# A change to a kernel

A Trainium2 kernel in raw Bass. Each change is traced through the code before it is run; then its result is given, and at the end why.

## The inputs

The reference program's inputs, by name, type and shape:

~~~text
x: float32 [32, 64, 256]
cond_1024: float32 [32, 256]
L0_cond_W: float32 [256, 512]
L0_cond_b: float32 [256]
L0_cond_alpha: float32 [256]
L0_ffn_W_A: float32 [8, 64, 256]
L0_ffn_W_B: float32 [8, 512, 64]
L0_ffn_W_up: float32 [8, 512, 256]
L0_ffn_W_down: float32 [8, 256, 512]
L1_cond_Wx: float32 [256, 256]
L1_cond_Wh: float32 [256, 256]
L1_cond_b: float32 [256]
L1_ffn_w1: float32 [1024, 256]
L1_ffn_w2: float32 [256, 1024]
~~~

## The kernel

This version passes the check below. Parts that the changes do not touch are left out, as marked.

~~~python
import numpy as np
import concourse.bass as bass
from concourse import mybir
from contextlib import ExitStack
F32 = mybir.dt.float32
F16 = mybir.dt.float16
I32 = mybir.dt.int32
ALU = mybir.AluOpType
ACT = mybir.ActivationFunctionType
AXX = mybir.AxisListType.X
P = 128
BATCH, STEPS, D = 32, 64, 256
KT = D // P
E, R, F = 8, 64, 512
FT = F // P
HID = 4 * D
HT = HID // P
NTOK = BATCH * STEPS
TILES = NTOK // P
SPT = P // BATCH
STILES = 2 * NTOK // P + E - 1
FAR = 1000
EARLY = 9
FIRST = 2 * EARLY - E + 1
CAP = NTOK // P
COLS = E * CAP
EARLY_COLS = E * EARLY
# ... lines 28 to 30 left out
def live(t, count=TILES):
    return not isinstance(t, int) or 0 <= t < count
def later(n):
    return not isinstance(n, int) or n >= 1
def adaln_ffn(nc, x_fm, x_tm, h0_fm, w0, biases, alpha, wa, wb, wup, wdn, w1c, w1, w2, out):
# ... lines 36 to 39 left out
    with ctx:
        def sb(name, shape, dt=F32):
            return ctx.enter_context(nc.sbuf_tensor(name, shape, dt))
        def sem(name):
            return ctx.enter_context(nc.semaphore(name))
        ident = sb("ident", [P, P], F16)
        ident_f = sb("ident_f", [P, P])
        ones = sb("ones", [P, P], F16)
        before = sb("before", [P, P], F16)
        onesf = sb("onesf", [P, P])
        iota_slot = sb("iota_slot", [P, P], F16)
        iota_pos = sb("iota_pos", [P, STILES], F16)
        token_id = sb("token_id", [P, TILES])
# ... lines 53 to 69 left out
        stage = [sb(f"stage{i}", [P, 4096]) for i in range(2)]
        rows = stage[1][:, :].rearrange("p (t d) -> p t d", t=TILES)
# ... lines 72 to 74 left out
        wdn_s = sb("wdn_s", [P, 2, FT, E, D], F16)
# ... lines 76 to 81 left out
        h_hi = [sb(f"h_hi{i}", [P, KT, P], F16) for i in range(2)]
# ... lines 83 to 89 stand in the diff
        score = sb("score", [P, E, TILES])
# ... lines 91 to 96 left out
        both = sb("both", [P, E, TILES], F16)
# ... lines 98 to 101 left out
        row_in = sb("row_in", [P, 2, TILES])
        col_of = sb("col_of", [P, 2, TILES])
# ... lines 104 to 119 left out
        diff = sb("diff", [P, TILES])
# ... lines 121 to 127 stand in the diff
        silu, act = (terms[:, c].rearrange("p s k b a -> p (s k b a)") for c in range(2))
        free_w = wrec[:, :, :, :].rearrange("p m k d -> p (m k d)")
# ... lines 130 to 136 stand in the diff
        peak2 = sb("peak2", [P, 4])
# ... lines 138 to 146 left out
        early = [z[:, a, 0:EARLY * P].bitcast(F16).rearrange("p (c t s) -> p c t s", c=2, t=EARLY) for a in range(2)]
# ... lines 148 to 163 stand in the diff
        hg = bank[2][:, 4 * KT * BATCH:5 * KT * BATCH].rearrange("p (k b) -> p k b", k=KT)
        used_7 = [0]
        def part_7(a, b=1):
            first = used_7[0]
            used_7[0] += a * b
            return bank[7][:, first:first + a * b]
        score_p, score2_p, rev_p, pick1_p = (part_7(E, EARLY).rearrange("p (e t) -> p e t", e=E) for _ in range(4))
        rk_p, rk2_p, first_col_p = (part_7(2, EARLY).rearrange("p (c t) -> p c t", c=2) for _ in range(3))
        load_p = part_7(E)
# ... lines 173 to 178 stand in the diff
        s_const = sem("s_const")
# ... lines 180 to 187 left out
        s_restage = [sem(f"s_restage{i}") for i in range(2)]
# ... lines 189 to 193 left out
        s_wts = sem("s_wts")
        s_prep = sem("s_prep")
        s_h0 = sem("s_h0")
        pre_ready = sem("pre_ready")
# ... lines 198 to 207 left out
        gate_mm = sem("gate_mm")
        ga_out = sem("ga_out")
        ga_st = [sem(f"ga_st{i}") for i in range(2)]
        sq_done = sem("sq_done")
# ... lines 212 to 216 left out
        sel_ready = [sem(f"sel_ready{c}") for c in range(2)]
# ... lines 218 to 223 stand in the diff
        s_diff = sem("s_diff")
# ... lines 225 to 228 left out
        position_mm = sem("position_mm")
# ... lines 230 to 237 stand in the diff
        gl_ready = sem("gl_ready")
        g_mm = sem("g_mm")
        u_mm = sem("u_mm")
        silu_r = sem("silu_r")
        act_r = sem("act_r")
# ... lines 243 to 254 left out
        x1_ready = sem("x1_ready")
        x1_hi_r = sem("x1_hi_r")
        x1_split = sem("x1_split")
        x1t_mm = sem("x1t_mm")
        x1t_ready = sem("x1t_ready")
        pre2 = sem("pre2")
        h2_ready = sem("h2_ready")
# ... lines 262 to 278 left out
        s_h0b = sem("s_h0b")
# ... lines 280 to 288 left out
        wst = [stage[0][:, c * KT * HID:(c + 1) * KT * HID] for c in range(2)]
        wq = [w1_q[:, :, :].rearrange("p k n -> p (k n)"), w2_q[:, :, :].rearrange("p k n -> p (k n)")]
        @block.sync
        def _(sp):
# ... lines 293 to 321 left out
            store_gates(TILES - 1, 1)
# ... lines 323 to 329 stand in the diff
                store_y(j, j % 4)
            def store_out(tile, par):
                sp.wait_ge(out_ready, tile + 1)
                sp.dma_start(out[bass.ds(tile * P, P), :], out_sb[par][:, :]).then_inc(out_st[par], 16)
# ... lines 334 to 336 left out
            sp.wait_ge(out_st[0], 16 * TILES // 2)
            sp.wait_ge(out_st[1], 16 * TILES // 2)
        @block.gpsimd
        def _(pool):
            own = [0]
            def then_wait(ins):
                own[0] += 1
                ins.then_inc(s_pool, 1)
                pool.wait_ge(s_pool, own[0])
            zq = TILES // 4
            def high(hi, src):
                return pool.tensor_scalar(hi, src, 1.0, 0.0, ALU.mult, ALU.add)
            def load_staged(n):
                for dst, src in staged[n]:
                    pool.dma_start(dst, src).then_inc(s_restage[n % 2], 16)
            def split_z(tile):
                cols = slice(tile * P, (tile + 1) * P)
                then_wait(high(z_hi[:, :, cols], z[:, :, cols]))
                pool.tensor_tensor(z_lo[:, :, cols], z[:, :, cols], z_hi[:, :, cols], ALU.subtract).then_inc(s_zs, 1)
            pool.memset(ident[:, :], 0.0).then_inc(s_pool, 1)
# ... lines 357 to 362 stand in the diff
                               base=0, pattern=[[-1, P]], channel_multiplier=1)
            pool.affine_select(out=ident[:, :], in_=ident[:, :], compare_op=ALU.not_equal, fill=1.0,
# ... lines 365 to 381 left out
            def split(hi, lo, src):
                then_wait(high(hi, src))
                return pool.tensor_tensor(lo, src, hi, ALU.subtract)
# ... lines 385 to 393 left out
            then_wait(split(wb_s[:, 0], wb_s[:, 1], stage[1][:, :].rearrange("p (e f) -> p e f", e=E)))
            load_staged(3)
            for k in range(KT):
                pool.wait_ge(s_restage[k], 16)
# ... lines 398 to 427 stand in the diff
                                        ).then_inc(gathered[par], 16)
                pool.indirect_dma_start(out=gs[par][:, 0:R], out_offset=None, in_=ga_dram[0:tokens * E, :],
# ... lines 430 to 438 stand in the diff
            pool.wait_ge(ga_st[0], 16 * TILES // 2)
            pool.wait_ge(ga_st[1], 16 * TILES // 2)
            def gather_y(t, par, c, tiles=STILES):
                if c == 0:
                    if live(t - 2):
                        pool.wait_ge(x1_ready, t - 1)
# ... lines 445 to 478 left out
        def _(sc):
# ... lines 480 to 487 left out
            def copy_gates(t, par):
                sc.wait_ge(gate_mm, t + 1)
                if live(t - 2):
                    sc.wait_ge(ga_st[par], 8 * (t - par))
                sc.activation(ga_s[par][:, :], bank[4 + par][:, :], ACT.Copy).then_inc(ga_out, 1)
            def copy_rows(t, par, half):
                if half == 0:
                    sc.wait_ge(rows_t, t + 1)
                    if live(t - 2):
                        sc.wait_ge(rows_st[par], 8 * (t - par))
                sc.activation(hs_out[par][:, half * D:(half + 1) * D], bank[3][:, half * P:(half + 1) * P].bitcast(F16),
                              ACT.Copy).then_inc(rows_out, 1)
            def square(t, par, half):
                if live(t - 1) and squares_of(t) is sq:
                    sc.wait_ge(score_done, 2 * t - 1 + half)
                cols = slice(half * 256, (half + 1) * 256)
                sc.activation(squares_of(t)[:, cols], bank[4 + par][:, cols], ACT.Square).then_inc(sq_done, 1)
            def gate_tile(k, par):
                for s in range(SPT):
                    n = SPT * k + s
                    cols = slice(s * BATCH, (s + 1) * BATCH)
                    sc.wait_ge(pre_ready, n + 1)
                    sc.wait_ge(hl_done, n + 1)
                    sc.activation(gate[:, :, :, 1], fm(par)[:, :, cols], ACT.Sigmoid).then_inc(gate_ready, 1)
                    if live(k - 1) and s in (1, 2):
                        copy_rows(k - 1, 1 - par, s - 1)
                    sc.wait_ge(v_ready, n + 1)
                    sc.activation(h_hi[par][:, :, cols], v[:, :, :, 1], ACT.Tanh).then_inc(hi_ready, 1)
# ... lines 516 to 523 stand in the diff
                sc.activation(terms[:, par, :, :, :, 0], z[:, :, bass.ds(t * P, P)].rearrange("p k (s b) -> p s k b", s=SPT),
# ... lines 525 to 528 left out
            sc.activation(iota_p, iota_slot[:, :], ACT.Copy).then_inc(s_table, 1)
            sc.activation(rev_p, rev_e[:, :, 0:EARLY], ACT.Copy).then_inc(s_table, 1)
# ... lines 531 to 537 left out
            with sc.Fori(2, (TILES - 2) // 2) as i:
                gate_tile(2 * i, 0)
# ... lines 540 to 548 stand in the diff
                    sc.wait_ge(y_st[b], 4 * (j - b))
# ... lines 550 to 556 left out
            def copy_in(j, par):
                sc.wait_ge(xt_mm, j + 1)
                if live(j - 2, STILES):
                    sc.wait_ge(u_mm, j - 1)
                    sc.wait_ge(g_mm, j - 1)
                sc.activation(xt[par][:, :, :, :].rearrange("p a k t -> p (a k t)"), bank[0][:, 0:D].bitcast(F16), ACT.Copy
                              ).then_inc(xt_ready, 1)
                sc.activation(gh_s[par][0:R, :], bank[0][0:R, 2 * P:3 * P], ACT.Copy).then_inc(gh_ready, 1)
            def silu_of(j, par):
                sc.wait_ge(g_mm, j + 1)
                if isinstance(j, int) and j == 0:
                    sc.wait_ge(hl_done, STEPS + 1)
                if live(j - 1, STILES):
                    sc.wait_ge(act_r, j)
# ... lines 571 to 596 stand in the diff
            with sc.Fori(3, (STILES - 3) // 4) as i:
                for q in range(1, 5):
                    expert_tile(4 * i + q, q % 4)
            def copy_x1t(t):
                sc.wait_ge(x1t_mm, t + 1)
# ... lines 602 to 626 left out
            def copy_xqt(t):
                sc.wait_ge(xqt_mm, t + 1)
                sc.activation(xqt[:, :, :], fm16(2, KT), ACT.Copy, bias=-ROUND).then_inc(xqt_ready, 1)
            def tanh_tile(k, par):
                for s in range(SPT):
                    if live(k):
                        n = SPT * k + s
# ... lines 634 to 640 stand in the diff
                        sc.activation(warm[:, 2:3], c_round[:, :], ACT.Gelu)
# ... lines 642 to 667 left out
        def _(pe):
# ... lines 669 to 708 left out
            def gates_of(t, par, first, end):
# ... lines 710 to 717 left out
                if end == 6:
                    ins.then_inc(gate_mm, 1)
            def gate_tile(k, par):
                for s in range(SPT):
                    n = SPT * k + s
                    if later(n):
                        pe.wait_ge(hi_ready, n)
                        recur(par, s, 0, lo_ready, n).then_inc(pre_ready, 1)
# ... lines 726 to 732 stand in the diff
                        z_project(k + 1, 1 - par, s - 2)
# ... lines 734 to 737 left out
                    if isinstance(k, int):
                        if (k, s) == (12, 1):
                            rank_early()
                        if (k, s) == (12, 2):
                            place_of(0, 6)
                        if (k, s) == (13, 3):
                            inverse_early(((0, 0), (0, 1), (0, 2), (0, 3)))
# ... lines 745 to 751 stand in the diff
                mm(o, before[:, :], chosen, start=True, stop=False, skip_group_check=True)
# ... lines 753 to 761 left out
            def rank_early():
                pe.wait_ge(both_ready[0], 1)
                ranks(6, 0, 0, EARLY).then_inc(rank_mm[0], 1)
            def rank_late():
                pe.wait_ge(both_ready[1], 1)
                ranks(1, 1, EARLY, TILES - EARLY).then_inc(rank_mm[1], 1)
            def place_of(c, b):
                pe.wait_ge(avail_ready[c], 1)
                mm(bank[b][:, 129:130], before[:, :], avail[:, c:c + 1], start=True, stop=True).then_inc(place_mm[c], 1)
            def inverse_early(pairs):
                pe.wait_ge(sel_ready[0], 1)
# ... lines 773 to 780 stand in the diff
                pe.wait_ge(sel_ready[1], 1)
                pe.wait_ge(hot_ready[1], n)
                for m in range(n):
                    ins = mm(bank[1][:, 256:384], late[0][:, m % 2, m // 2, :], late[1][:, m % 2, m // 2, :],
                             start=m == 0, stop=m == n - 1)
                ins.then_inc(inv_mm[1], 1)
            def list_of(c, b):
                n = (FIRST, STILES - FIRST)[c]
                pe.wait_ge(inv_ready[c], 1)
                mm(bank[b][:, 132:132 + n], col_e[:, :], sel[:, 0:n], start=True, stop=True)
                mm(bank[b][:, 196:196 + n], inv_s[:, :], sel[:, 0:n], start=True, stop=True).then_inc(list_mm[c], 1)
# ... lines 792 to 808 left out
            def experts():
                packed = pe.snap(word_reg, min_val=0, max_val=E ** 4 - 1)
                found = {}
                def expert(c):
                    if c not in found:
                        found[c] = pe.snap((packed >> 3 * (c + 1)) & (E - 1), min_val=0, max_val=E - 1)
                    return found[c]
                return expert
            parts = ((0, 0), (0, 1), (1, 0))
# ... lines 818 to 831 stand in the diff
                    pe.wait_ge(silu_r, j)
                for part in range(2):
# ... lines 834 to 836 left out
            def up(j, par, kt, e):
# ... lines 838 to 859 left out
            def down(j, e):
# ... lines 861 to 864 left out
                for n, (ft, a, b) in enumerate(todo):
                    if n == 2 * FT:
                        pe.wait_ge(at_lo_r, j + 1)
                    ins = mm(bank[6][:, 0:D], act_t[:, a, ft, :], w_slice(wdn_s, b, ft, e),
# ... lines 869 to 885 stand in the diff
                    down(j - 1, expert(c - 1))
                if live(j + 1, STILES):
                    up(j + 1, 1 - par, 0, expert(c + 1))
            transposed_in(0, 0)
            pe.wait_ge(hi_ready, STEPS)
            gates_of(TILES - 1, 1, 0, 4)
            pe.wait_ge(lo_ready, STEPS)
            gates_of(TILES - 1, 1, 4, 6)
            rows_of(TILES - 1, 1)
            pe.wait_ge(s_wts, 1)
            pe.wait_ge(s_word, 1)
            load_word(0)
# ... lines 898 to 915 stand in the diff
                if m == 6:
# ... lines 917 to 920 left out
                    mm(bank[1][:, 384:384 + COLS], position_of[:, :], ident[:, :], start=True, stop=True
                       ).then_inc(position_mm, 1)
            with pe.Fori(7, (STILES - 5) // 2) as i:
# ... lines 924 to 940 stand in the diff
            def x1_project(t, par, ft):
                if ft == 0:
# ... lines 943 to 980 left out
            def tanh_tile(k, par):
                for s in range(SPT):
                    if live(k):
                        n = SPT * k + s
                        if later(n):
                            pe.wait_ge(h2_ready, n)
# ... lines 987 to 989 left out
                    if isinstance(k, int) and (k, s) == (0, 0):
# ... lines 991 to 997 stand in the diff
# ... lines 998 to 1031 left out
        def _(dve):
            ve = nc.vector
            own = [0]
            def link(ins):
                own[0] += 1
                ins.then_inc(s_prep, 1)
                dve.wait_ge(s_prep, own[0])
# ... lines 1039 to 1041 left out
            ve.memset(c_inv127[:, :], 1.0 / 127.0)
# ... lines 1043 to 1049 stand in the diff
            link(ve.memset(leak[:, :, :], 1.0))
# ... lines 1051 to 1061 left out
            last = slice(P - BATCH, P)
# ... lines 1063 to 1084 left out
            def gate_tile(k, par):
                for s in range(SPT):
# ... lines 1087 to 1093 left out
                    if isinstance(k, int):
# ... lines 1095 to 1106 left out
                        if (k, s) in hot_after_scan:
# ... lines 1108 to 1113 stand in the diff
                    nxt = terms[:, par, s + 1] if s + 1 < SPT else terms[:, 1 - par, 0]
# ... lines 1115 to 1135 left out
            def sum_squares(t, half):
                dve.wait_ge(sq_done, 2 * t + half + 1)
                es = slice(half * E // 2, (half + 1) * E // 2)
                of = score if isinstance(t, int) and t >= EARLY else score_p
                ve.tensor_reduce(by_token(of[:, es, bass.ds(t, 1)]),
                                 squares_of(t)[:, half * 256:(half + 1) * 256].rearrange("p (a e r) -> p a e r", a=1, r=R),
                                 AXX, ALU.add).then_inc(score_done, 1)
# ... lines 1143 to 1147 left out
            def largest(c, of, n):
                src, rev = tables(c, of)
                link(ve.tensor_reduce(top[:, c, of], by_token(src), AXX, ALU.max))
                link(ve.tensor_tensor(rt_a[:, :, of], src, top[:, c:c + 1, of].broadcast_to([P, E, n]), ALU.is_equal))
            def lowest_index(c, of):
                src, rev = tables(c, of)
                link(ve.tensor_tensor(rt_b[:, :, of], rt_a[:, :, of], rev, ALU.mult))
                link(ve.tensor_reduce(best[:, c, of], by_token(rt_b[:, :, of]), AXX, ALU.max))
            def choose(c, of, n):
                src, rev = tables(c, of)
                chosen = best[:, c:c + 1, of].broadcast_to([P, E, n])
                if of is ea and c == 1:
                    ve.tensor_tensor(pick1_p[:, :, :], rev, chosen, ALU.is_equal)
                link(ve.tensor_tensor(pick[:, c, :, of], rev, chosen, ALU.is_equal))
            def without_first(of):
                to = tables(1, of)[0]
                link(ve.scalar_tensor_tensor(to, pick[:, 0, :, of], -BIG, tables(0, of)[0], ALU.mult, ALU.add))
# ... lines 1165 to 1219 left out
            def hots_late(first, end):
                for n in range(first, end):
                    c, t = n % 2, n // 2
                    of = EARLY + t
                    ve.tensor_scalar(late[0][:, c, t, :], iota_slot[:, :], col_of[:, c, of:of + 1], None, ALU.is_equal)
                    ve.tensor_scalar(late[1][:, c, t, :], iota_slot[:, :], row_in[:, c, of:of + 1],
                                     token_id[:, of:of + 1], ALU.is_equal, ALU.mult).then_inc(hot_ready[1], 1)
            def pick_late(c):
                largest(c, la, late_n)
                lowest_index(c, la)
                choose(c, la, late_n)
                if c == 0:
                    without_first(la)
# ... lines 1233 to 1289 left out
            def look_up(first, end):
                for t in range(first, end):
                    for c in range(2):
                        ins = ve.scalar_tensor_tensor(products[:, t - first, c], iota_slot[:, :], col_of[:, c, t:t + 1], position_all[:, :],
# ... lines 1294 to 1302 left out
            def root_step():
                link(ve.reciprocal(root_q[:, :, :], root[:, :, :]))
                link(ve.tensor_tensor(root_q[:, :, :], root_q[:, :, :], top[:, :, :], ALU.mult))
                link(ve.tensor_tensor(root[:, :, :], root[:, :, :], root_q[:, :, :], ALU.add))
                link(ve.tensor_scalar(root[:, :, :], root[:, :, :], 0.5, None, ALU.mult))
            def mix_difference():
                ve.tensor_tensor(diff[:, :], root[:, 0, :], root[:, 1, :], ALU.subtract).then_inc(s_diff, 1)
# ... lines 1310 to 1314 left out
            def gates_low(j, par):
                dve.wait_ge(gh_ready, j + 1)
                ve.tensor_tensor(gh_s[par][R:P, :], bank[0][0:R, 2 * P:3 * P], gh_s[par][0:R, :], ALU.subtract
                                 ).then_inc(gl_ready, 1)
            def act_low(j, par):
# ... lines 1320 to 1326 stand in the diff
                    dve.wait_ge(silu_r, j + 1)
                    dve.wait_ge(u_mm, j + 1)
# ... lines 1329 to 1381 stand in the diff
            expert_tile(13, 1)
# ... lines 1383 to 1394 left out
            for m in range(8):
                expert_tile(16 + m, m % 2)
                c, cols = m // 4, quarter[m % 4]
# ... lines 1398 to 1405 left out
            def row_of(t):
                return rows[:, bass.ds(t, 1), :].rearrange("p a d -> p (a d)")
            def combine_first(t, par):
                dve.wait_ge(c_gath[par], 16 * (t - par) + 32)
                if isinstance(t, int) and live(t - 1):
                    dve.wait_ge(x1_ready, t)
                ve.scalar_tensor_tensor(xa[:, :], ya[par][:, :], mixw[:, 0, bass.ds(t, 1)], row_of(t),
                                        ALU.mult, ALU.add).then_inc(c_xa, 1)
            def combine_second(t, par):
# ... lines 1415 to 1445 stand in the diff
                ve.tensor_reduce(peak[:, 0:1], bank[2][:, 0:D], AXX, ALU.max,
# ... lines 1447 to 1475 left out
            def tanh_tile(k, par):
                early = isinstance(k, int) and k < 2
                for s in range(SPT):
                    if live(k):
# ... lines 1480 to 1494 stand in the diff
                        if live(k - 1):
                            scale_input(k - 1, 1 - par)
                        if early:
# ... lines 1498 to 1511 stand in the diff
                            combine_second(k + 3, 1 - par)
                    if s == 3:
# ... lines 1514 to 1516 left out
                            scale_hidden(k - 2)
# ... lines 1518 to 1523 stand in the diff
                tanh_tile(2 * i, 0)
# ... lines 1525 to 1555 left out
~~~

## The check

Each version is built for the chip and then run in the instruction-level simulator with its race detector on. The run must end, and the outputs must be finite and agree with the reference within bounds. A version can fail by a data race, a semaphore race, a deadlock, NaN or inf, wrong values, a read of memory that it has not written, or a refusal by the build. The simulator fills memory that was never written with NaN and refuses most reads of bytes that still belong to an earlier tile.

## Change 1, to the kernel above

~~~diff
--- before.py
+++ after.py
@@ -83,7 +83,6 @@
         h_lo = [sb(f"h_lo{i}", [P, KT, P], F16) for i in range(2)]
         warm = sb("warm", [P, 3])
         h0 = sb("h0", [P, KT, BATCH])
-        h32 = sb("h32", [P, KT, BATCH])
         hs_out = [sb(f"hs_out{i}", [P, 2 * D], F16) for i in range(2)]
         ga_s = [sb(f"ga_s{i}", [P, E * R]) for i in range(2)]
         sq = sb("sq", [P, E * R])
@@ -121,7 +120,7 @@
         mixw = sb("mixw", [P, 2, TILES])
         idx = [sb(f"idx{i}", [P, 2], I32) for i in range(2)]
         xs = [sb(f"xs{i}", [P, 2 * D], F16) for i in range(2)]
-        gs = [sb(f"gs{i}", [P, 2 * R]) for i in range(2)]
+        gs = [sb(f"gs{i}", [P, 2 * R]) for i in range(4)]
         xt = [sb(f"xt{i}", [P, 2, KT, P], F16) for i in range(2)]
         gh_s = [sb(f"gh_s{i}", [P, P], F16) for i in range(2)]
         terms = sb("terms", [P, 2, SPT, KT, BATCH, 2])
@@ -130,7 +129,8 @@
         act_s = free_w[:, 0:F].bitcast(F16).rearrange("p (a f) -> p a f", a=2)
         act_t = free_w[:, F:2 * F].bitcast(F16).rearrange("p (a k t) -> p a k t", a=2, k=FT)
         xa = free_w[:, 2 * F:2 * F + D]
-        x1_s = free_w[:, 2 * F + D:2 * F + 2 * D].bitcast(F16).rearrange("p (a d) -> p a d", a=2)
+        x1_s = [free_w[:, 2 * F + D:2 * F + 2 * D].bitcast(F16).rearrange("p (a d) -> p a d", a=2),
+                sq[:, 0:D].bitcast(F16).rearrange("p (a d) -> p a d", a=2)]
         x1t = free_w[:, 2 * F + 2 * D:2 * F + 3 * D].bitcast(F16).rearrange("p (a k t) -> p a k t", a=2, k=KT)
         peak = sb("peak", [P, 4])
         deq1 = [sb(f"deq1{i}", [P, 1]) for i in range(2)]
@@ -148,16 +148,17 @@
         late = [free[:, a * (TILES - EARLY) * P:(a + 1) * (TILES - EARLY) * P].bitcast(F16
                      ).rearrange("p (c t s) -> p c t s", c=2, t=TILES - EARLY) for a in range(2)]
         free_hi = z_hi[:, :, :].rearrange("p k t -> p (k t)").bitcast(F32)
+        xs += [free_hi[:, c * D:(c + 1) * D].bitcast(F16) for c in range(2)]
         hid = [free_hi[:, c * HID:(c + 1) * HID] for c in range(2)]
         free_lo = z_lo[:, :, :].rearrange("p k t -> p (k t)").bitcast(F32)
         hq = free[:, 3 * n_oh + n_oh // 2:4 * n_oh].bitcast(F16)
         hqt = free[:, 2 * n_oh:2 * n_oh + n_oh // 2].bitcast(F16).rearrange("p (k t) -> p k t", k=HT)
-        last_sq = free_lo[:, 2 * D:2 * D + E * R]
+        last_sq = {TILES - 2: free_lo[:, 4 * D:4 * D + E * R], TILES - 1: free_lo[:, 2 * D:2 * D + E * R]}
         ya, yb, out_sb = ([free_lo[:, (2 * b + c) * D:(2 * b + c + 1) * D] for c in range(2)]
                           for b in (1, 2, 3))
         y_sb = [free_lo[:, c * D:(c + 1) * D] for c in (0, 1, 6, 7)]
         def squares_of(t):
-            return last_sq if isinstance(t, int) and t == TILES - 1 else sq
+            return last_sq.get(t, sq) if isinstance(t, int) else sq
         bank = [ctx.enter_context(nc.psum_tensor(f"bank{i}", [P, 512], F32)) for i in range(8)]
         gate = bank[2][:, 0:2 * KT * BATCH].rearrange("p (k b a) -> p k b a", k=KT, a=2)
         v = bank[2][:, 2 * KT * BATCH:4 * KT * BATCH].rearrange("p (k b a) -> p k b a", k=KT, a=2)
@@ -173,6 +174,9 @@
         iota_p = part_7(P)
         def fm(b, n=KT):
             return bank[b][:, 0:n * P].rearrange("p (k t) -> p k t", k=n)
+        def state(k, s):
+            b = 3 if s else 2 if isinstance(k, int) and k == 0 else 6
+            return bank[b][:, D:D + KT * BATCH].rearrange("p (k b) -> p k b", k=KT)
         def fm16(b, n):
             return bank[b][:, 0:n * P // 2].bitcast(F16).rearrange("p (k t) -> p k t", k=n)
         s_round = sem("s_round")
@@ -218,6 +222,8 @@
         hot_ready = [sem(f"hot_ready{c}") for c in range(2)]
         hot_pool = sem("hot_pool")
         s_places = sem("s_places")
+        s_quant = sem("s_quant")
+        s_x = sem("s_x")
         inv_mm = [sem(f"inv_mm{c}") for c in range(2)]
         inv_ready = [sem(f"inv_ready{c}") for c in range(2)]
         list_mm = [sem(f"list_mm{c}") for c in range(2)]
@@ -230,8 +236,8 @@
         s_slot = sem("s_slot")
         s_tanh = sem("s_tanh")
         idx_ready = sem("idx_ready")
-        gathered = [sem(f"gathered{i}") for i in range(2)]
-        gathered_g = [sem(f"gathered_g{i}") for i in range(2)]
+        gathered = [sem(f"gathered{i}") for i in range(4)]
+        gathered_g = [sem(f"gathered_g{i}") for i in range(4)]
         xt_mm = sem("xt_mm")
         xt_ready = sem("xt_ready")
         gh_ready = sem("gh_ready")
@@ -323,7 +329,23 @@
             def store_y(j, b):
                 sp.wait_ge(y_out, j + 1)
                 sp.dma_start(y_dram[bass.ds(j * P, P), :], y_sb[b][:, :]).then_inc(y_st[b], 16)
-            with sp.Fori(0, STILES // 4) as i:
+            w1_to, w2_to = (wst[c].rearrange("p (k n) -> p k n", k=n) for c, n in ((0, KT), (1, HT)))
+            w1_from, w2_from = (w.rearrange("(k p) n -> p k n", p=P) for w in (w1, w2))
+            x_from = x_tm.rearrange("(t p) d -> p t d", p=P)
+            def load_part(n):
+                if n < 2:
+                    sp.dma_start(w1_to[:, n:n + 1, :], w1_from[:, n:n + 1, :]).then_inc(s_quant, 16)
+                elif n < 4:
+                    part = slice((n - 2) * HT // 2, (n - 1) * HT // 2)
+                    sp.dma_start(w2_to[:, part, :], w2_from[:, part, :]).then_inc(s_quant, 16)
+                else:
+                    part = slice((n - 4) * TILES // 4, (n - 3) * TILES // 4)
+                    sp.dma_start(rows[:, part, :], x_from[:, part, :]).then_inc(s_x, 16)
+            sp.wait_ge(s_wts, 1)
+            for j in range(8):
+                store_y(j, j % 4)
+                load_part(j)
+            with sp.Fori(2, STILES // 4) as i:
                 for b in range(4):
                     store_y(4 * i + b, b)
             for j in range(STILES // 4 * 4, STILES):
@@ -357,6 +379,8 @@
             pool.memset(ident_f[:, :], 0.0).then_inc(s_pool, 1)
             pool.memset(before[:, :], 1.0).then_inc(s_pool, 1)
             pool.memset(ones[:, :], 1.0)
+            for x in gs[2:]:
+                pool.memset(x[:, R:2 * R], 0.0)
             own[0] = 3
             pool.wait_ge(s_pool, 3)
             pool.affine_select(out=ident_f[:, :], in_=ident_f[:, :], compare_op=ALU.not_equal, fill=1.0,
@@ -398,30 +422,32 @@
                 src = stage[k][:, 0:UPE].rearrange("p (e f) -> p e f", e=E)
                 then_wait(split(wup_s[:, 0, k], wup_s[:, 1, k], src))
                 load_staged(4 + k)
+            def hot_second(t):
+                pool.tensor_scalar(early[0][:, 1, t, 0:EARLY_COLS], iota_slot[:, 0:EARLY_COLS], col_of[:, 1, t:t + 1], None,
+                                   ALU.is_equal)
+                pool.tensor_scalar(early[1][:, 1, t, :], iota_slot[:, :], row_in[:, 1, t:t + 1], token_id[:, t:t + 1],
+                                   ALU.is_equal, ALU.mult).then_inc(hot_pool, 1)
             for k in range(2):
                 pool.wait_ge(s_restage[k], 32)
                 src = stage[k][:, :].rearrange("p (k e f) -> p k e f", k=2, e=E)
                 for t in range(2):
-                    then_wait(split(wdn_s[:, 0, 2 * k + t], wdn_s[:, 1, 2 * k + t], src[:, t]))
+                    ft = 2 * k + t
+                    then_wait(high(wdn_s[:, 0, ft], src[:, t]))
+                    if ft == FT - 1:
+                        pool.wait_ge(s_places, 1)
+                        for n in range(EARLY):
+                            hot_second(n)
+                    then_wait(pool.tensor_tensor(wdn_s[:, 1, ft], src[:, t], wdn_s[:, 0, ft], ALU.subtract))
             pool.sem_inc(s_wts, 1)
-            pool.wait_ge(s_places, 1)
-            for t in range(EARLY):
-                pool.tensor_scalar(early[0][:, 1, t, 0:EARLY_COLS], iota_slot[:, 0:EARLY_COLS], col_of[:, 1, t:t + 1], None,
-                                   ALU.is_equal)
-                pool.tensor_scalar(early[1][:, 1, t, :], iota_slot[:, :], row_in[:, 1, t:t + 1], token_id[:, t:t + 1],
-                                   ALU.is_equal, ALU.mult).then_inc(hot_pool, 1)
-            pool.dma_start(stage[0][:, 0:KT * HID].rearrange("p (k n) -> p k n", k=KT),
-                           w1.rearrange("(k p) n -> p k n", p=P)).then_inc(s_restage[0], 16)
-            pool.dma_start(stage[0][:, KT * HID:2 * KT * HID].rearrange("p (k n) -> p k n", k=HT),
-                           w2.rearrange("(k p) n -> p k n", p=P)).then_inc(s_restage[0], 16)
-            pool.dma_start(rows, x_tm.rearrange("(t p) d -> p t d", p=P)).then_inc(s_restage[1], 16)
             pool.wait_ge(s_rows, 16)
             def split_rec(m):
                 then_wait(split(wrec_hi[:, m], wrec_lo[:, m], wrec[:, m]))
             pool.wait_ge(s_route, 1)
             def gather_h(j, par, tokens=NTOK):
-                if live(j - 2, STILES):
-                    pool.wait_ge(xt_mm, j - 1)
+                if j == 2:
+                    pool.wait_ge(pre_ready, STEPS - SPT + 1)
+                if j >= 4:
+                    pool.wait_ge(xt_mm, (j - 3, j - 1)[j >= 6])
                     pool.sem_inc(waited, 1)
                 pool.indirect_dma_start(out=xs[par][:, :], out_offset=None, in_=hs_dram[0:tokens, :],
                                         in_offset=bass.IndirectOffsetOnAxis(ap=row_of_slot[:, j, 0:1], axis=0)
@@ -430,9 +456,9 @@
                                         in_offset=bass.IndirectOffsetOnAxis(ap=row_of_slot[:, j, 1:2], axis=0)
                                         ).then_inc(gathered_g[par], 16)
             for j in range(FIRST):
-                gather_h(j, j % 2, EARLY * P)
-                if j in (1, 2):
-                    split_rec(j + 1)
+                gather_h(j, j if j < 4 else j % 2, EARLY * P)
+                if j in (5, 7):
+                    split_rec((j - 1) // 2)
             pool.wait_ge(s_route, 2)
             pool.wait_ge(rows_st[0], 16 * TILES // 2)
             pool.wait_ge(rows_st[1], 16 * TILES // 2)
@@ -516,8 +542,9 @@
                     sc.activation(hg[:, :, :], v[:, :, :, 1], ACT.Tanh).then_inc(h_ready, 1)
                     if live(k - 2) and s == 0:
                         copy_gates(k - 2, par)
-                    if live(k - 2) and s >= 2:
-                        square(k - 2, par, s - 2)
+                    shift = 1 if isinstance(k, int) and k == TILES - 1 else 2
+                    if live(k - 2) and 0 <= s - shift < 2:
+                        square(k - 2, par, s - shift)
                     if live(k + 1) and s == 1:
                         copy_z(k + 1, 1 - par)
             def copy_z(t, par):
@@ -540,9 +567,6 @@
                 gate_tile(2 * i + 1, 1)
             gate_tile(TILES - 2, 0)
             gate_tile(TILES - 1, 1)
-            sc.wait_ge(gate_mm, TILES - 1)
-            square(TILES - 2, 0, 0)
-            square(TILES - 2, 0, 1)
             def store_tile(j, b):
                 sc.wait_ge(y_mm, j + 1)
                 if live(j - 4, STILES):
@@ -571,26 +595,29 @@
                 sc.activation(silu[:, :], bank[2][:, :], ACT.Silu).then_inc(silu_r, 1)
             def expert_tile(j, q):
                 par = q % 2
-                if live(j, STILES) and not (isinstance(j, int) and j == 0):
+                if live(j, STILES):
                     silu_of(j, par)
                 if live(j - 1, STILES):
                     act_high(j - 1, 1 - par)
+                if isinstance(j, int) and j == 1:
+                    copy_rows(TILES - 1, 1, 0)
+                    copy_rows(TILES - 1, 1, 1)
                 if live(j + 2, STILES):
                     copy_in(j + 2, par)
                 if live(j - 1, STILES):
                     store_tile(j - 1, (q - 1) % 4)
             copy_in(0, 0)
-            copy_gates(TILES - 2, 0)
+            sc.wait_ge(gate_mm, TILES - 1)
+            square(TILES - 2, 0, 0)
+            square(TILES - 2, 0, 1)
             sc.activation(warm[:, 1:2], c_round[:, :], ACT.Silu)
             silu_of(0, 0)
             copy_in(1, 1)
             sc.wait_ge(gate_mm, TILES)
             square(TILES - 1, 1, 0)
             square(TILES - 1, 1, 1)
-            copy_gates(TILES - 1, 1)
-            copy_rows(TILES - 1, 1, 0)
-            copy_rows(TILES - 1, 1, 1)
-            for j in range(13):
+            copy_in(2, 0)
+            for j in range(1, 13):
                 expert_tile(j, j % 4)
             sc.wait_ge(s_diff, 1)
             sc.activation(mixw[:, 0, :], diff[:, :], ACT.Tanh, scale=0.5).then_inc(s_tanh, 1)
@@ -634,7 +661,7 @@
                         cols = slice(s * BATCH, (s + 1) * BATCH)
                         sc.wait_ge(pre2, n + 1)
                         sc.activation(h_hi[par][:, :, cols], fm(par)[:, :, cols], ACT.Tanh)
-                        sc.activation(h32[:, :, :], fm(par)[:, :, cols], ACT.Tanh).then_inc(h2_ready, 1)
+                        sc.activation(state(k, s), fm(par)[:, :, cols], ACT.Tanh).then_inc(h2_ready, 1)
                     if isinstance(k, int) and (k, s) == (0, 0):
                         store_tile(STILES - 1, (STILES - 1) % 4)
                     if isinstance(k, int) and (k, s) == (1, 3):
@@ -726,7 +753,7 @@
                     else:
                         recur(par, s, 0, None, None).then_inc(pre_ready, 1)
                     if isinstance(k, int) and (k, s) == (14, 2):
-                        inverse_early(((1, 4), (1, 5), (1, 6), (1, 7), (1, 8), (0, 7), (0, 8)))
+                        inverse_early(((0, 7), (0, 8), (1, 5), (1, 6), (1, 7), (1, 8)))
                     if isinstance(k, int) and (k, s) == (14, 3):
                         list_of(0, 6)
                     if live(k + 1) and s >= 2:
@@ -745,7 +772,7 @@
                         if (k, s) == (14, 0):
                             inverse_early(((0, 4), (0, 5), (0, 6)))
                         if (k, s) == (14, 1):
-                            inverse_early(((1, 0), (1, 1), (1, 2), (1, 3)))
+                            inverse_early(((1, 0), (1, 1), (1, 2), (1, 3), (1, 4)))
             def ranks(b, c, first, n):
                 o = bank[b][:, 0:E * n].rearrange("p (e t) -> p e t", e=E)
                 chosen = both[:, :, first:first + n]
@@ -773,8 +800,8 @@
                 for c, t in pairs:
                     pe.wait_ge((hot_ready[0], hot_pool)[c], t + 1)
                     ins = mm(bank[6][0:EARLY_COLS, 256:384], early[0][:, c, t, 0:EARLY_COLS], early[1][:, c, t, :],
-                             start=(c, t) == (0, 0), stop=(c, t) == (0, EARLY - 1))
-                if (c, t) == (0, EARLY - 1):
+                             start=(c, t) == (0, 0), stop=(c, t) == (1, EARLY - 1))
+                if (c, t) == (1, EARLY - 1):
                     ins.then_inc(inv_mm[0], 1)
             def inverse_late():
                 n = 2 * (TILES - EARLY)
@@ -818,14 +845,17 @@
             def w_slice(w, part, kt, e):
                 return w[:, part, kt, bass.ds(e, 1), :].rearrange("p a n -> p (a n)")
             def transposed_in(j, par):
-                pe.wait_ge(gathered[par], 8 * (j - par) + 16)
+                first = isinstance(j, int) and j < 4
+                b = j if first else par
+                count = 16 if first else 8 * (j - par)
+                pe.wait_ge(gathered[b], count)
                 if live(j - 1, STILES):
                     pe.wait_ge(xt_ready, j)
                     pe.wait_ge(gl_ready, j)
                 for c in range(2 * KT):
-                    nc.tensor.transpose(fm16(0, 4)[:, c, :], xs[par][:, c * P:(c + 1) * P], ident[:, :])
-                pe.wait_ge(gathered_g[par], 8 * (j - par) + 16)
-                nc.tensor.transpose(bank[0][:, 2 * P:3 * P], gs[par][:, :], ident_f[:, :]).then_inc(xt_mm, 1)
+                    nc.tensor.transpose(fm16(0, 4)[:, c, :], xs[b][:, c * P:(c + 1) * P], ident[:, :])
+                pe.wait_ge(gathered_g[b], count)
+                nc.tensor.transpose(bank[0][:, 2 * P:3 * P], gs[b][:, :], ident_f[:, :]).then_inc(xt_mm, 1)
             def gate_product(j, par, e):
                 pe.wait_ge(gl_ready, j + 1)
                 if live(j - 1, STILES):
@@ -869,17 +899,22 @@
                              start=n == 0, stop=n == len(todo) - 1)
                 ins.then_inc(y_mm, 1)
             def expert_tile(j, par, expert, c, word_of=None):
-                if live(j - 1, STILES):
+                if live(j - 1, STILES) and not (isinstance(j, int) and j == 1):
                     transposed_act(j - 1, 1 - par)
                 up(j, par, 1, expert(c))
                 if word_of is not None:
                     load_word(word_of)
-                if isinstance(j, int) and j == 0:
-                    transposed_in(1, 1)
                 if live(j + 2, STILES):
                     transposed_in(j + 2, par)
-                if isinstance(j, int) and j == 6:
-                    list_of(1, 1)
+                if isinstance(j, int):
+                    if j == 2:
+                        rank_late()
+                    if j == 3:
+                        place_of(1, 1)
+                    if j == 6:
+                        inverse_late()
+                    if j == 7:
+                        list_of(1, 1)
                 if live(j + 1, STILES):
                     gate_product(j + 1, 1 - par, expert(c + 1))
                 if live(j - 1, STILES):
@@ -898,18 +933,17 @@
             expert = experts()
             load_word(1)
             gate_product(0, 0, expert(0))
+            transposed_in(1, 1)
             up(0, 0, 0, expert(0))
-            expert_tile(0, 0, expert, 0)
+            up(0, 0, 1, expert(0))
+            transposed_act(0, 0)
+            gate_product(1, 1, expert(1))
+            transposed_in(2, 0)
+            up(1, 1, 0, expert(1))
             for m in range(8):
                 expert = experts()
                 expert_tile(2 * m + 1, 1, expert, 0)
-                if m == 0:
-                    rank_late()
-                if m == 2:
-                    inverse_late()
                 expert_tile(2 * m + 2, 0, expert, 1, None if 2 * m + 3 == FIRST - 2 else 2 * m + 3)
-                if m == 0:
-                    place_of(1, 1)
                 if 2 * m + 3 == FIRST - 2:
                     pe.wait_ge(s_word, 2)
                     load_word(2 * m + 3)
@@ -924,17 +958,17 @@
                 expert = experts()
                 expert_tile(2 * i + 3, 1, expert, 0)
                 expert_tile(2 * i + 4, 0, expert, 1, 2 * i + 5)
-            def x1_transposed(t):
+            def x1_transposed(t, par):
                 pe.wait_ge(x1_split, t + 1)
                 if live(t - 1):
                     pe.wait_ge(x1t_ready, t)
                 at = 1 if isinstance(t, int) and t == 0 else 3
                 for c in range(2 * KT):
                     ins = nc.tensor.transpose(fm16(at, 4)[:, c, :],
-                                              x1_s[:, c // KT, (c % KT) * P:(c % KT + 1) * P], ident[:, :])
+                                              x1_s[par][:, c // KT, (c % KT) * P:(c % KT + 1) * P], ident[:, :])
                 ins.then_inc(x1t_mm, 1)
             expert = experts()
-            x1_transposed(0)
+            x1_transposed(0, 0)
             expert_tile(STILES - 2, 1, expert, 0)
             expert_tile(STILES - 1, 0, expert, 1)
             transposed_act(STILES - 1, 0)
@@ -991,7 +1025,7 @@
                         down(STILES - 1, expert(1))
                     if s == 0:
                         if live(k + 1):
-                            x1_transposed(k + 1)
+                            x1_transposed(k + 1, 1 - par)
                         if live(k - 1):
                             if isinstance(k, int) and k == TILES:
                                 pe.wait_ge(lo2, STEPS)
@@ -1043,7 +1077,7 @@
             ve.memset(bias_s[:, :, :], 0.0)
             ve.memset(near[:, :], 0.0)
             ve.memset(inv_s[:, :], 0.0)
-            for x in gs:
+            for x in gs[:2]:
                 ve.memset(x[:, R:2 * R], 0.0)
             ve.memset(taken[:, :], 0.0)
             ve.memset(gate[:, :, :, 0], 0.0)
@@ -1108,6 +1142,8 @@
                             hot_early(hot_after_scan[k, s])
                         if (k, s) == (14, 3):
                             list_rows(0, 6)
+                        if k == TILES - 1 and s >= 2:
+                            sum_squares(k - 2, s - 2)
                     dve.wait_ge(h_ready, n + 1)
                     ve.tensor_tensor(h_lo[par][:, :, cols], hg[:, :, :], h_hi[par][:, :, cols],
                                      ALU.subtract).then_inc(lo_ready, 1)
@@ -1320,7 +1356,7 @@
                 dve.wait_ge(at_hi_r, j + 1)
                 ve.tensor_tensor(act_t[:, 1, :, :].rearrange("p k t -> p (k t)"), bank[(7, 3)[par]][:, :],
                                  act_t[:, 0, :, :].rearrange("p k t -> p (k t)"), ALU.subtract).then_inc(at_lo_r, 1)
-            def expert_tile(j, par, gates_low_ahead=None):
+            def expert_tile(j, par):
                 if live(j - 1, STILES):
                     act_low(j - 1, 1 - par)
                 if live(j, STILES):
@@ -1329,53 +1365,65 @@
                     if live(j - 1, STILES):
                         dve.wait_ge(at_mm, j)
                     ve.tensor_tensor(act[:, :], silu[:, :], bank[4 + par][:, :], ALU.mult).then_inc(act_r, 1)
-                if gates_low_ahead is not None:
-                    gates_low(1, 1)
                 if live(j + 2, STILES):
                     gates_low(j + 2, par)
-            sum_squares(TILES - 3, 0)
-            sum_squares(TILES - 3, 1)
+            def copy_gates(t, par):
+                dve.wait_ge(gate_mm, t + 1)
+                dve.wait_ge(ga_st[par], 8 * (t - par))
+                ve.tensor_copy(ga_s[par][:, :], bank[4 + par][:, :]).then_inc(ga_out, 1)
+            def multiply(j, par):
+                dve.wait_ge(silu_r, j + 1)
+                dve.wait_ge(u_mm, j + 1)
+                ve.tensor_tensor(act[:, :], silu[:, :], bank[4 + par][:, :], ALU.mult).then_inc(act_r, 1)
+            copy_gates(TILES - 2, 0)
             gates_low(0, 0)
             sum_squares(TILES - 2, 0)
             sum_squares(TILES - 2, 1)
-            expert_tile(0, 0, gates_low_ahead=1)
+            copy_gates(TILES - 1, 1)
+            multiply(0, 0)
+            gates_low(1, 1)
             sum_squares(TILES - 1, 0)
             sum_squares(TILES - 1, 1)
             dve.wait_ge(score_done, 2 * TILES)
-            pick_late(0)
+            largest(0, la, late_n)
+            gates_low(2, 0)
+            lowest_index(0, la)
+            choose(0, la, late_n)
+            without_first(la)
+            expert_tile(1, 1)
             pick_late(1)
             count_both(la)
             loads(1, la)
-            expert_tile(1, 1)
+            expert_tile(2, 0)
             times_rank(1)
             ranks_late()
-            expert_tile(2, 0)
-            hots_late(0, 6)
             expert_tile(3, 1)
             place_tiles(1, 1)
-            hots_late(6, 11)
+            hots_late(0, 4)
             expert_tile(4, 0)
-            hots_late(11, 2 * late_n)
+            hots_late(4, 9)
             expert_tile(5, 1)
+            hots_late(9, 2 * late_n)
+            expert_tile(6, 0)
             add_inverse_late()
-            expert_tile(6, 0)
+            expert_tile(7, 1)
             list_rows(1, 1)
             list_words(1)
-            expert_tile(7, 1)
+            expert_tile(8, 0)
             positions()
             root_start()
             root_step()
-            expert_tile(8, 0)
-            root_step()
-            root_step()
-            mix_difference()
-            link(ve.tensor_copy(h_hi[1][:, :, last], h0[:, :, :]))
-            link(ve.tensor_tensor(h_lo[1][:, :, last], h0[:, :, :], h_hi[1][:, :, last], ALU.subtract))
-            dve.sem_inc(s_h0b, 1)
-            dve.wait_ge(s_restage[0], 64)
+            dve.wait_ge(s_quant, 64)
             quarter = [slice(q * 512, (q + 1) * 512) for q in range(4)]
             for m in range(4):
                 expert_tile(9 + m, (9 + m) % 2)
+                if m < 2:
+                    root_step()
+                if m == 2:
+                    mix_difference()
+                    link(ve.tensor_copy(h_hi[1][:, :, last], h0[:, :, :]))
+                    link(ve.tensor_tensor(h_lo[1][:, :, last], h0[:, :, :], h_hi[1][:, :, last], ALU.subtract))
+                    dve.sem_inc(s_h0b, 1)
                 for q in (2 * m % 4, 2 * m % 4 + 1):
                     ve.tensor_reduce(wabs[:, m // 2, q:q + 1], wst[m // 2][:, quarter[q]], AXX, ALU.add,
                                      apply_absolute_value=True).then_inc(s_wsum, 1)
@@ -1415,31 +1463,30 @@
                 dve.wait_ge(c_xa, t + 1)
                 ve.scalar_tensor_tensor(row_of(t), yb[par][:, :], mixw[:, 1, bass.ds(t, 1)], xa[:, :],
                                         ALU.mult, ALU.add).then_inc(x1_ready, 1)
-            def x1_high(t):
-                if isinstance(t, int):
-                    dve.wait_ge(x1_ready, t + 1)
-                if live(t - 1):
-                    dve.wait_ge(x1t_mm, t)
-                ve.tensor_scalar(x1_s[:, 0, :], row_of(t), 1.0, None, ALU.mult).then_inc(x1_hi_r, 1)
-            def x1_low(t):
+            def x1_high(t, par):
+                dve.wait_ge(x1_ready, t + 1)
+                if live(t - 2):
+                    dve.wait_ge(x1t_mm, t - 1)
+                ve.tensor_scalar(x1_s[par][:, 0, :], row_of(t), 1.0, None, ALU.mult).then_inc(x1_hi_r, 1)
+            def x1_low(t, par):
                 dve.wait_ge(x1_hi_r, t + 1)
-                ve.tensor_tensor(x1_s[:, 1, :], row_of(t), x1_s[:, 0, :], ALU.subtract).then_inc(x1_split, 1)
+                ve.tensor_tensor(x1_s[par][:, 1, :], row_of(t), x1_s[par][:, 0, :], ALU.subtract).then_inc(x1_split, 1)
             for j in range(29, STILES):
                 expert_tile(j, j % 2)
                 if j == 30:
-                    dve.wait_ge(s_restage[1], 48)
+                    dve.wait_ge(s_x, 64)
                     combine_first(0, 0)
                     combine_second(0, 0)
                 if j == 31:
-                    x1_high(0)
-                    x1_low(0)
+                    x1_high(0, 0)
+                    x1_low(0, 0)
                 if j == 36:
                     combine_first(1, 1)
                     combine_second(1, 1)
                 if j == STILES - 2:
-                    x1_high(1)
+                    x1_high(1, 1)
                 if j == STILES - 1:
-                    x1_low(1)
+                    x1_low(1, 1)
             act_low(STILES - 1, 0)
             def peak_input(t):
                 dve.wait_ge(htm_mm, t + 1)
@@ -1480,15 +1527,13 @@
                         n = SPT * k + s
                         cols = slice(s * BATCH, (s + 1) * BATCH)
                         dve.wait_ge(h2_ready, n + 1)
-                        ve.tensor_tensor(h_lo[par][:, :, cols], h32[:, :, :], h_hi[par][:, :, cols],
+                        ve.tensor_tensor(h_lo[par][:, :, cols], state(k, s), h_hi[par][:, :, cols],
                                          ALU.subtract).then_inc(lo2, 1)
                     if s == 0:
                         if live(k - 3):
                             quantiser_hidden(k - 3, 1 - par)
                         if live(k - 5):
                             write_out(k - 5, 1 - par)
-                        if live(k + 2) and not early:
-                            x1_high(k + 2)
                         if live(k - 1):
                             peak_input(k - 1)
                     if s == 1:
@@ -1498,14 +1543,13 @@
                             combine_first(k + 2, par)
                             combine_second(k + 2, par)
                         if live(k + 2) and not early:
-                            x1_low(k + 2)
+                            x1_low(k + 2, par)
                         if live(k + 3) and not early:
                             combine_first(k + 3, 1 - par)
                     if s == 2:
                         if early:
-                            x1_high(k + 2)
-                        if early:
-                            x1_low(k + 2)
+                            x1_high(k + 2, par)
+                            x1_low(k + 2, par)
                         if live(k - 2):
                             peak_hidden(k - 2, par, 0)
                         if live(k + 3) and not early:
@@ -1518,6 +1562,8 @@
                         if early and k == 1:
                             combine_first(4, 0)
                             combine_second(4, 0)
+                        if live(k + 3) and not (early and k == 0):
+                            x1_high(k + 3, 1 - par)
             for k in range(8):
                 tanh_tile(k, k % 2)
             with dve.Fori(4, (TILES - 4) // 2) as i:
~~~

### Trace

1. Hunks in order.
 - `h32` goes; `gs` becomes four buffers.
 - `x1_s` becomes a pair, the second over `sq`.
 - `xs[2..3]` lie over `free_hi`; `last_sq` gains TILES-2.
 - `state(k, s)` lies in bank 2, 3 or 6, columns 256..319.
 - `s_quant` and `s_x` are new; `gathered` and `gathered_g` have four each.
 - SP takes over the w1, w2 and x loads, between `store_y` calls.
 - Pool clears `gs[2:]` and runs `hot_second` inside the wdn split; `gather_h` waits change.
 - ACT moves squares and `copy_rows(15)`; `copy_gates(14)` and `(15)` move to DVE.
 - PE reorders the early inverse, late routing and tiles 0..2.
 - DVE reorders tiles 0..12, and `x1_high`/`x1_low` take a parity.

2. Space. `h32` frees 2*32*4 = 256 bytes per partition; two `gs` add 1024. Growth is 768 bytes, and the total cannot be formed from the printed lines.

3. Do the four gather buffers count correctly? `gathered[0]` takes j=0, 4, 6. PE waits 16 for j<4, then 8*(j-par): j=4 gives 32, j=5 gives 32, j=6 gives 48, and the last, j=38, gives 304 = 16*19. These match. For reuse, j=4 waits `xt_mm` 1, j=5 waits 2, j=6 waits 5, so each previous transpose of the buffer has ended. The `waited` total drops by two; no consumer of it is printed.

4. Do `xs[2..3]` hit live data? `free_hi` columns 0..511 are f16 elements 0..1023, so k=0 and z tiles 0..7. Gather 2 waits `pre_ready` 61, in scan tile 15, after those projections. The upper halves of `gs[2:]` are cleared by Pool, and later waited Pool instructions precede the gathers. The lower halves come from the DMA. No unwritten byte is read there.

5. Square buffers: TILES-2 uses `free_lo` 4D..6D, f16 2048..3071, so k=1 and tiles 0..7, already consumed. The tile-14 square no longer needs a score wait. `x1_s[1]` over `sq` is written near tile 37, long after `sum_squares(13)`.

6. SP loads: `wait_ge(s_wts, 1)` follows the last waited wdn subtract, so both stages are free. Four w parts give 64 on `s_quant`; four x parts give 64 on `s_x`; the DVE waits agree. Eight unrolled stores, then `Fori(2, 9)`, cover j=0..35; the tail covers 36..38. No old `s_restage[0]` 64 wait is left in the printed lines.

7. Can the late routing stall? DVE makes `both_ready[1]` after tile 1; PE reads it in tile 2, after `up` and `transposed_in(4)`. `avail` follows DVE tile 2; `place_of` is in PE tile 3. Fourteen hots end after DVE tile 5; `inverse_late` is in PE tile 6. `add_inverse_late` follows DVE tile 6; `list_of(1, 1)` is in PE tile 7. The word wait comes after PE tile 8. Every producer is ahead, and no cycle shows.

8. First tiles: ACT `copy_in(1)` needs `xt_mm` 2, and PE issues `transposed_in(1, 1)` before `up(0)`. `copy_in(2, 0)` needs `xt_mm` 3, after `transposed_act(0, 0)`, which needs DVE `multiply(0, 0)`. That needs `silu_r` 1 and `u_mm` 1, both available. DVE `copy_gates(14)` needs `ga_st[0]` 112, seven even stores through tile 12; this holds.

9. `ga_out` now has two incrementing engines. DVE adds 15 after the last scan tile, having waited on `h_ready` for step 63. ACT's `copy_gates(13)` stands earlier on its FIFO queue, so the count is not ambiguous.

10. Are the tile-14 readers of bank 4 ordered? DVE does `dve.wait_ge(gate_mm, t + 1)` and copies all of `bank[4 + par]`. ACT does `sc.wait_ge(gate_mm, TILES - 1)` and squares `bank[4 + par][:, cols]`. Both wait on value 15. ACT's intervening `copy_in(0, 0)` depends on `xt_mm`, not on the DVE copy; the DVE copy waits on no `sq_done`. No printed line orders these reads. The Trainium skill's PSUM page says ScalarE and VectorE reading one bank and quadrant together raise a collision, reads against reads included. The same pair meets in bank 5 at `gate_mm` 16. Before the change both operations were on ACT. Whether the simulator's detector counts two reads is not shown.

11. There is a following write: `up(0, 0, 0)` fills bank 4. Formerly the tile-14 `copy_gates` on ACT came after both squares, so its `ga_out` covered them. Now `ga_out` 15 comes from DVE and does not cover them. PE's printed waits before `up` (`gl_ready` 1, `xt_ready` 1) do not cover square(14) either. The body of `up` is left out, so a wait on `sq_done` there cannot be excluded.

12. Does bank 3 have the same problem? `copy_rows(TILES - 1, 1, 0)` reads bank 3 in ACT tile 1, after `silu_of(1)` and `act_high(0)`. `transposed_act(1)` uses bank `(7, 3)[par]`, so bank 3. The formerly implied chain was copy_rows, `silu_r` 2, `act_r` 2. Now `silu_r` 2 fires before the copies. PE's other prior waits, such as `silu_r` 2, `gl_ready` 3 and the `at_*` results of tile 0, are all earlier on ACT than the copies. `copy_in(3)`, which follows the copies, gates `transposed_in(4)` and later PE work, all after `transposed_act(1)`. The waits inside `transposed_act` are left out; on the printed lines, a PE write and an ACT read of bank 3 are unordered.

13. `state`: bank 3 is used for s=1..3, while `x1_transposed` writes bank 3 columns 0..255 at s=0. ACT's s=1 write waits `pre2`, issued by PE after those transposes, and PE completes in order. The use of bank 2 at (0,0) avoids `down(38)` in bank 6. The DVE subtract has one PSUM input, so it is legal. The ACT read of transposed x1 is not printed.

14. x1 pairing: `x1_high(4, 0)` runs at k=1, s=3, after `combine_second(4, 0)`, and waits `x1t_mm` 3, so tile 2 has left `x1_s[0]`. `x1_low(4, 0)` follows at k=2, s=1. A middle trip k=6 does high(9, 1), then low(9, 1) at k=7. The last is high(15, 1) at k=12. Parities agree.

15. Early inverse: the (1,8) pair is now last, and both `stop` and the increment moved to it. Pool reaches `hot_second` before the final subtract, and `s_places` does not depend on `s_wts` in the printed lines.

16. Weighing. Arithmetic, buffers and progress close. Moving `copy_gates` to DVE leaves unordered reads in banks 4 and 5 and weakens the cover for `up`; moving `copy_rows(15)` behind `silu_of(1)` drops the printed order before bank 3 is rewritten. The earliest is bank 4. Left-out waits could close the write cases, so the forecast is a PSUM race with moderate confidence.

Verdict before the run: it fails with a data race (chance of passing: 46 in 100).

### Result

The version failed with a data race.

~~~text
PsumBankConflict: PSUM bank conflict (core 0): DVE READ(bank4) and the earlier Activation READ(bank4) both use PSUM bank 4, partitions 0-31, and nothing orders them: the earlier instruction is Activation instruction #291 and engine DVE is only synchronized with Activation instructions through #287.
Prior Instruction I-1313 : ACT Activation out=[dt.float32@z_lo_set+1280:[[2048, 128], [1, 256]]] in=[dt.float32@bank4_set+256:[[512, 128], [1, 256]], 0, 1, 0] func=ActivationFunctionType.Square  update:S[sq_done]++1
Current Instruction I-7655 : DVE TensorCopy wait:S[ga_st0]>=112 out=[dt.float32@ga_s0_set:[[512, 128], [1, 512]]] in=[dt.float32@bank4_set:[[512, 128], [1, 512]]]  update:S[ga_out]++1
~~~

## Trying a fix

Step 10 found this: I-7655 is `copy_gates(14, 0)` on DVE, I-1313 (Activation #291) is `square(14, 0, 1)`, and DVE knows Activation only through #287. `copy_gates` must wait for `sq_done`, 30 and 32, which also closes step 11. Step 12's likely bank 3 race gets a `rows_out` wait.

~~~diff
--- before.py
+++ after.py
@@ -900,4 +900,6 @@
                 ins.then_inc(y_mm, 1)
             def expert_tile(j, par, expert, c, word_of=None):
+                if isinstance(j, int) and j == 2:
+                    pe.wait_ge(rows_out, 2 * TILES)
                 if live(j - 1, STILES) and not (isinstance(j, int) and j == 1):
                     transposed_act(j - 1, 1 - par)
@@ -1371,4 +1373,5 @@
                 dve.wait_ge(gate_mm, t + 1)
                 dve.wait_ge(ga_st[par], 8 * (t - par))
+                dve.wait_ge(sq_done, 2 * t + 2)
                 ve.tensor_copy(ga_s[par][:, :], bank[4 + par][:, :]).then_inc(ga_out, 1)
             def multiply(j, par):
~~~

Both DVE gate copies now follow the ACT squares of their bank, and no square waits for them: `square(15)` needs only `copy_in(1, 1)` and `silu_of(0, 0)`, whose printed needs come earlier. The 32 increments of `rows_out` precede tile 2's activation transposes without a cycle. No space is added. A PSUM pair in left-out code, such as around `state` or late routing, may still show, so confidence is moderate. Chance of passing: 60 in 100.

The patched version passed the check.

The run confirms that ordering `copy_gates` after the squares cures the fault; the patched version was not run on a chip. The DVE copies, and `gates_low(0, 0)` behind the first, give up their freedom to overlap those squares. The `sq_done` wait closes step 11 on printed lines: `gates_low(0, 0)` stands behind `copy_gates(14, 0)` on DVE, and PE waits for its `gl_ready` 1 in `gate_product(0, 0)` before `up(0, 0, 0)`. In the same way `gl_ready` 2 covers bank 5 before `up(1, 1, 0)`. The sentence that no square waits for the copies is too broad: `square(15)` stands behind `silu_of(0, 0)`, whose `g_mm` 1 needs `gl_ready` 1, so it does wait for `copy_gates(14, 0)`; it also waits for `gate_mm` 16. There is still no cycle, because that copy waits for the squares of tile 14, `gate_mm` 15 and `ga_st[0]` 112, none of which needs `square(15)`. The `rows_out` wait guesses at `transposed_act`, was not tested alone, and may be more order than needed.

## Why change 1 failed

The deciding rule is in the message and in the Trainium skill's PSUM page: a ScalarE read and a VectorE read of one bank and quadrant at once collide. Before the change both readers stood on Activation, so no semaphore was needed between them. That page measured errors and mostly wrong data, so a chip would be harmed whenever the two overlap (not run).

The trace in hindsight. Step 10 decided it, and named bank 5 as the twin. Its doubt whether the detector counts two reads is settled by the message.

Steps 11 and 12 rested on left-out bodies (`up`, `transposed_act`). The patched version orders the squares of tile 14 before `gl_ready` 1, for which PE waits before `up(0, 0, 0)`, and it puts a `rows_out` wait before the bank 3 rewrite of step 12. The pass does not show whether either write was unordered without the patch. Step 7 also leaned on unprinted code for what makes `avail`.

To carry over. When one of two readers of the same PSUM bank and quadrant moves from Activation to DVE, check that a semaphore wait, direct or through a chain, orders the two reads: a shared wait on the producing matmul does not, and reads against reads collide.
